# A change to a kernel

A Trainium2 kernel in raw Bass. Each change is traced through the code before it is run; then its result is given, and at the end why.

## The inputs

From the reference program:

~~~python
kernel_name = 'mk_decoder_preln_d2_seqx_r4_569f78'
~~~

The reference program's inputs, by name, type and shape:

~~~text
x: float32 [8, 256, 256]
ctx_2048: float32 [8, 256, 512]
mask_BxS2_fk1: float32 [8, 256]
mask_BxS2_if0: int32 [8, 256]
L0_attn_W_alpha_w: float32 [256, 256]
L0_attn_W_alpha_b: float32 [256]
L0_attn_W_B_w: float32 [256, 256]
L0_attn_W_B_b: float32 [256]
L0_attn_W_C_w: float32 [256, 256]
L0_attn_W_C_b: float32 [256]
L0_attn_D_param: float32 [256]
L0_attn_ln_w: float32 [256]
L0_attn_ln_b: float32 [256]
L0_xattn_W_src: float32 [512, 512]
L0_xattn_b_src: float32 [512]
L0_xattn_W_tgt: float32 [256, 256]
L0_xattn_b_tgt: float32 [256]
L0_xattn_W_out: float32 [256, 512]
L0_xattn_b_out: float32 [256]
L0_ffn_Wg: float32 [256, 8]
L0_ffn_W1: float32 [8, 256, 352]
L0_ffn_W2: float32 [8, 256, 352]
L0_ffn_W3: float32 [8, 352, 256]
L0_ffn_Ws1: float32 [256, 704]
L0_ffn_Ws2: float32 [256, 704]
L0_ffn_Ws3: float32 [704, 256]
L1_attn_W_query: float32 [16, 256, 16]
L1_attn_W_key: float32 [16, 256, 16]
L1_attn_W_val: float32 [16, 256, 16]
L1_attn_W_out: float32 [16, 16, 256]
L1_xattn_W_in: float32 [256, 256]
L1_xattn_b_in: float32 [256]
L1_xattn_g_res: float32 [256]
L1_xattn_g_init: float32 [512]
L1_ffn_clip_x: float32 [1]
L1_ffn_clip_down: float32 [1]
L1_ffn_w_gate: float32 [704, 256]
L1_ffn_w_up: float32 [704, 256]
L1_ffn_w_down: float32 [256, 704]
~~~

## The kernel

This version passes the check below. Parts that the changes do not touch are left out, as marked.

~~~python
from contextlib import ExitStack
import numpy as np
import concourse.bass as bass
from concourse import mybir
F32, F16, BF16, I32 = mybir.dt.float32, mybir.dt.float16, mybir.dt.bfloat16, mybir.dt.int32
ALU = mybir.AluOpType
ACT = mybir.ActivationFunctionType
AX = mybir.AxisListType.X
ds = bass.ds
P = 128
B, S, D, CD = 8, 256, 256, 512
T = B * S
NT = T // P
BLK = 512
NB = T // BLK
# ... lines 16 to 34 left out
NEW = 2 * KD * H + NHC * D
# ... lines 36 to 44 left out
def wait(eng, sem, count):
    if not (isinstance(count, int) and count <= 0):
        eng.wait_ge(sem, count)
# ... lines 48 to 52 left out
def prepare(nc, k, a):
    with ExitStack() as ctx:
# ... lines 55 to 57 left out
        high = ctx.enter_context(nc.semaphore("w_high"))
        low = ctx.enter_context(nc.semaphore("w_low"))
# ... lines 60 to 73 left out
        def _(act):
            for i, (lo, hi) in enumerate(zip(cuts, cuts[1:])):
                act.wait_ge(w_in[i], 16)
                nc.scalar.activation(k.sw[0][:, lo:hi], stage[:, lo:hi], ACT.Copy, scale=WS).then_inc(high, 1)
        @block.vector
        def _(dve):
            nc.vector.memset(k.ones[:], 1.0)
            nc.vector.memset(k.ones16[:], 1.0)
            for i, (lo, hi) in enumerate(zip(cuts, cuts[1:])):
                dve.wait_ge(high, i + 1)
                nc.vector.scalar_tensor_tensor(k.sw[1][:, lo:hi], stage[:, lo:hi], WS, k.sw[0][:, lo:hi],
                                               ALU.mult, ALU.subtract).then_inc(low, 1)
        @block.gpsimd
        def _(pool):
# ... lines 88 to 90 left out
            nc.gpsimd.affine_select(out=k.ident[:], in_=k.ident[:], compare_op=ALU.not_equal, fill=1.0,
# ... lines 92 to 94 left out
def layer_stats(nc, k, tag, ctx, second):
    sem = lambda n: ctx.enter_context(nc.semaphore(f"{tag}_{n}"))
    k.s_stats, k.s_aggr, k.s_rstd, k.s_fac = sem("stats"), sem("aggr"), sem("rstd"), sem("fac")
    def dve_part(dve):
        with dve.Fori(0, NT) as t:
            nc.vector.bn_stats(k.st[:, ds(t, 1), :], k.X[:, ds(t, 1), :]).then_inc(k.s_stats, 1)
# ... lines 101 to 121 left out
def normalise(nc, k, tag, second=False, w=None, b=None):
    with ExitStack() as ctx:
        sem = lambda n: ctx.enter_context(nc.semaphore(f"{tag}_{n}"))
        xn = ctx.enter_context(nc.sbuf_tensor(f"{tag}_xn", [P, NT, D], F32))
        full = ctx.enter_context(nc.sbuf_tensor(f"{tag}_full", [P, 2, KD, BLK], F32))
        dve_stats, pool_stats = layer_stats(nc, k, tag, ctx, second)
        s_xn, s_turned, s_full, s_high, s_low = sem("xn"), sem("turned"), sem("full"), sem("high"), sem("low")
        block = ctx.enter_context(nc.Block())
        @block.vector
        def _(dve):
            dve_stats(dve)
            dve.wait_ge(k.s_fac, 1)
            with dve.Fori(0, NT) as t:
                nc.vector.tensor_scalar(xn[:, ds(t, 1), :], k.X[:, ds(t, 1), :], k.mv[:, ds(t, 1), 0],
                                        k.fac[:, ds(t, 1)], ALU.subtract, ALU.mult).then_inc(s_xn, 1)
            for i in range(NB):
                dve.wait_ge(s_high, i + 1)
                nc.vector.tensor_tensor(k.nT[1][:, :, i * BLK:(i + 1) * BLK], full[:, i % 2],
                                        k.nT[0][:, :, i * BLK:(i + 1) * BLK], ALU.subtract).then_inc(s_low, 1)
# ... lines 141 to 155 left out
        def _(act):
            for i in range(NB):
                if i >= 2:
                    act.wait_ge(s_low, i - 1)
# ... lines 160 to 165 left out
                nc.scalar.activation(k.nT[0][:, :, i * BLK:(i + 1) * BLK], full[:, i % 2], ACT.Copy).then_inc(s_high, 1)
def ssm(nc, k):
    with ExitStack() as ctx:
        sb = lambda n, s, d=F32: ctx.enter_context(nc.sbuf_tensor("ssm_" + n, s, d))
        sem = lambda n: ctx.enter_context(nc.semaphore("ssm_" + n))
# ... lines 171 to 173 left out
        s_au, s_evac, s_scan, s_high, s_low = sem("au"), sem("evac"), sem("scan"), sem("high"), sem("low")
        s_y, s_n1, s_x, s_res = sem("y"), sem("n1"), sem("x"), sem("res")
# ... lines 176 to 178 left out
        def _(pe):
            def alpha_u(i):
                wait(pe, s_evac, 4 * i)
                for m, (name, _, _, _) in enumerate(AU):
                    for c in range(KD):
                        n = 0
                        for kc in range(KD):
                            for pw, px in PASSES:
                                mm = nc.tensor.matmul(k.ps[:, 2 * m + c, :],
                                                      weight(k, name, kc, pw)[:, c * P:(c + 1) * P],
                                                      k.nT[px][:, kc, ds(i * BLK, BLK)],
# ... lines 190 to 192 left out
            def y(i):
                pe.wait_ge(s_low, i + 1)
                wait(pe, s_x, TB * i)
                for j in range(TB):
                    n = 0
                    for kc in range(KD):
                        for ph, pw in PASSES:
                            mm = nc.tensor.matmul(k.ps[:, 4 + j, 0:D], h_split[ph][:, kc, ds(i * BLK + j * P, P)],
# ... lines 201 to 211 left out
        def _(act):
            with act.Fori(0, NB) as i:
                for m, (_, bias, fn, dst) in enumerate(AU):
                    for c in range(KD):
                        act.wait_ge(s_au, 4 * i + 2 * m + c + 1)
                        nc.scalar.activation(dst[:, c, ds(i * BLK, BLK)], k.ps[:, 2 * m + c, :], fn,
                                             scale=1.0 / WS, bias=k.vec[:, bias + c:bias + c + 1]).then_inc(s_evac, 1)
        @block.gpsimd
        def _(pool):
            with pool.Fori(0, NB) as i:
                cols = ds(i * BLK, BLK)
                pool.wait_ge(s_scan, 4 * i + 4)
                nc.gpsimd.tensor_copy(h_split[0][:, :, cols], h[:, :, cols]).then_inc(s_high, 1)
                pool.wait_ge(s_high, i + 1)
                nc.gpsimd.tensor_tensor(h_split[1][:, :, cols], h[:, :, cols], h_split[0][:, :, cols],
                                        ALU.subtract).then_inc(s_low, 1)
        @block.vector
        def _(dve):
            def scans(i):
                dve.wait_ge(s_evac, 4 * i + 4)
                for c in range(KD):
                    for b in range(BLK // S):
                        cols = ds(i * BLK + b * S, S)
                        nc.vector.tensor_tensor_scan(h[:, c, cols], alpha[:, c, cols], u[:, c, cols], 0.0,
                                                     ALU.mult, ALU.add).then_inc(s_scan, 1)
            def residual(i):
                for j in range(TB):
                    t = ds(i * TB + j, 1)
# ... lines 240 to 245 left out
                    nc.vector.tensor_tensor(res[:, 0, :], res[:, 1, :], k.X[:, ds(n, 1), :], ALU.add).then_inc(s_res, 1)
# ... lines 247 to 250 left out
                    nc.vector.scalar_tensor_tensor(k.X[:, ds(n, 1), :], k.ps[:, 4 + j, 0:D], 1.0 / WS, res[:, 1, :],
# ... lines 252 to 263 left out
def cross_project(nc, k, a, A):
    with ExitStack() as ctx:
        sb = lambda n, s, d=F32: ctx.enter_context(nc.sbuf_tensor("xp_" + n, s, d))
        sem = lambda n: ctx.enter_context(nc.semaphore("xp_" + n))
# ... lines 268 to 271 left out
        masked = sb("masked", [P, 2, BLK])
# ... lines 273 to 276 left out
        s_ctx = [sem("ctx0"), sem("ctx1")]
        s_mask, s_ch, s_cl, s_qk, s_biased, s_masked = sem("mask"), sem("ch"), sem("cl"), sem("qk"), sem("biased"), sem("masked")
        s_high, s_low, s_v, s_vt, s_vm, s_o, s_x = (sem(n) for n in ("high", "low", "v", "vt", "vm", "o", "x"))
        s_out = [sem(f"out{m}") for m in range(4)]
        s_neg, s_negout, s_xb, s_fill = sem("neg"), sem("negout"), sem("xb"), sem("fill")
# ... lines 282 to 297 left out
        def _(pe):
            def two_blocks(ii):
                for s in range(2):
                    i = 2 * ii + s
                    for m, (name, c, _) in enumerate(UNITS):
# ... lines 303 to 305 left out
                        for kc in range(KD if name == "tgt" else KC):
                            src = (lambda p: k.nT[p][:, kc, ds(i * BLK, BLK)]) if name == "tgt" else \
# ... lines 308 to 310 left out
                        mm.then_inc(s_qk, 1)
                    for j in range(TB):
# ... lines 313 to 316 left out
                        mm.then_inc(s_v, 1)
                        wait(pe, s_x, TB * i + j - 1)
                        for kc in range(KD):
                            mm = three_pass(nc, k.ps[:, 4 + j % 2, 0:D], lambda p: k.nT[p][:, kc, ds(i * BLK + j * P, P)],
                                            lambda p: weight(k, "o", kc, p), kc == 0, kc == KD - 1)
                        mm.then_inc(s_o, 1)
            peeled(pe, NB // 2, two_blocks)
        @block.scalar
        def _(act):
            for i in range(NB):
                act.wait_ge(s_ctx[i % 2], 16 * (i // 2 + 1))
                if i >= 2:
                    act.wait_ge(s_v, TB * (i - 1))
                nc.scalar.activation(ctx_h[:, i % 2], ctx_in[:, i % 2], ACT.Copy).then_inc(s_ch, 1)
                for m, (_, _, v) in enumerate(UNITS):
                    n = 4 * i + m
                    act.wait_ge(s_qk, n + 1)
                    if n >= 2:
                        act.wait_ge(s_masked, n - 1)
                    nc.scalar.activation(biased[:, n % 2, :], k.ps[:, m % 2, :], ACT.Identity, scale=1.0 / WS,
                                         bias=k.vec[:, v:v + 1]).then_inc(s_biased, 1)
                    act.wait_ge(s_masked, n + 1)
                    if n >= 4:
                        act.wait_ge(s_out[m], 32 * i)
                    nc.scalar.activation(qk_h[:, m, :], masked[:, n % 2, :], ACT.Copy).then_inc(s_high, 1)
                for m in range(4):
                    act.wait_ge(s_low, 4 * i + m + 1)
                    for p, part in enumerate((qk_h, qk_l)):
                        act.dma_start(A.rows_of(k.xqk, m, p)[:, :, i * BLK:(i + 1) * BLK], part[:, m, :]).then_inc(s_out[m], 16)
            for m in range(4):
                act.wait_ge(s_out[m], 32 * NB)
        @block.vector
        def _(dve):
            dve.wait_ge(s_mask, 48)
            nc.vector.tensor_scalar(negm[:], negm[:], 0.0, NEG, ALU.is_equal, ALU.mult).then_inc(s_neg, 1)
            dve.wait_ge(s_neg, 1)
            nc.vector.tensor_copy(negh[:], negm[:]).then_inc(s_neg, 1)
            for i in range(NB):
                for m in range(4):
                    n = 4 * i + m
                    dve.wait_ge(s_biased, n + 1)
                    if n >= 2:
                        dve.wait_ge(s_low, n - 1)
                    nc.vector.tensor_tensor(masked[:, n % 2, :], biased[:, n % 2, :], mask_row[:, i * BLK:(i + 1) * BLK],
                                            ALU.mult).then_inc(s_masked, 1)
                for j in range(TB):
                    n = TB * i + j
                    dve.wait_ge(s_v, n + 1)
                    if n >= 2:
                        dve.wait_ge(s_vm, n - 1)
                    nc.vector.scalar_tensor_tensor(vtmp[:, n % 2, :], k.ps[:, 2 + j % 2, 0:D], 1.0 / WS, k.rows[:, R_BV, :],
                                                   ALU.mult, ALU.add).then_inc(s_vt, 1)
                    dve.wait_ge(s_xb, n + 1)
                    dve.wait_ge(s_o, n + 1)
                    nc.vector.scalar_tensor_tensor(k.X[:, n, :], k.ps[:, 4 + j % 2, 0:D], 1.0 / WS, k.X[:, n, :],
                                                   ALU.mult, ALU.add).then_inc(s_x, 1)
        @block.gpsimd
        def _(pool):
            A.fill(nc, pool, s_fill)
            for i in range(NB):
                pool.wait_ge(s_ch, i + 1)
                nc.gpsimd.tensor_tensor(ctx_l[:, i % 2], ctx_in[:, i % 2], ctx_h[:, i % 2], ALU.subtract).then_inc(s_cl, 1)
                for j in range(TB):
                    n = TB * i + j
                    nc.gpsimd.tensor_tensor(k.X[:, n, :], k.X[:, n, :], k.rows[:, R_BO, :], ALU.add).then_inc(s_xb, 1)
                for m in range(4):
                    n = 4 * i + m
                    pool.wait_ge(s_high, n + 1)
                    nc.gpsimd.tensor_tensor(qk_l[:, m, :], masked[:, n % 2, :], qk_h[:, m, :], ALU.subtract).then_inc(s_low, 1)
                for j in range(TB):
                    n = TB * i + j
                    pool.wait_ge(s_vt, n + 1)
                    nc.gpsimd.tensor_scalar(k.V[:, n, :], vtmp[:, n % 2, :], k.mask_col[:, n:n + 1], None, ALU.mult).then_inc(s_vm, 1)
class Heads:
    def __init__(self, nc, k, ctx, tag, heads, dim, masked):
        sb = lambda n, s, d=F32: ctx.enter_context(nc.sbuf_tensor(tag + n, s, d))
        self.tag, self.heads, self.dim, self.masked = tag, heads, dim, masked
        self.top = 96 if masked else 64
        self.shift = self.top + 1
        self.groups = heads // 4
        self.units = 2 * self.groups
        self.wide = S if dim < 32 else 2 * S
        self.Q, self.K = sb("Q", [P, NSLOT * heads, S], F16), sb("K", [P, NSLOT * heads, S], F16)
        self.V = sb("Vb", [P, 2, 2, heads * 32])
    def rows_of(self, qk, m, part):
# ... lines 402 to 414 stand in the diff
def over_batches(eng, step):
    step(0, 0)
    step(1, 1)
    with eng.Fori(1, B // 2 - 1) as i:
        step(2 * i, 0)
        step(2 * i + 1, 1)
    step(B - 2, 0)
    step(B - 1, 1)
def attention(nc, k, A, qk, wname, wk0, negmask):
    tag, heads, dim, top, shift = A.tag, A.heads, A.dim, A.top, A.shift
    Q, K, V, G, UN = A.Q, A.K, A.V, A.groups, A.units
    MU = 2 * UN
    HALF = UN // 2
    NC = G * S
    scale = float(dim) ** -0.5
    loads = 5 if negmask is not None else 4
    den_row = 0 if dim == 32 else dim
    with ExitStack() as ctx:
        sb = lambda n, s, d=F32: ctx.enter_context(nc.sbuf_tensor(tag + n, s, d))
        sem = lambda n: ctx.enter_context(nc.semaphore(tag + n))
        pT = sb("pT", [P, 2, 4 * S])
        nmx = sb("nmx", [P, 2, 2, heads])
        nmT = sb("nmT", [heads, 2, S], F16)
        sums = sb("sums", [P, 2, A.wide // S, NC])
        den, rec = sb("den", [P, heads * S // P]), sb("rec", [P, heads * S // P])
        rec_d = nc.dram_tensor(tag + "rec_d", (4, NC), F32, kind="Internal").ap()
        recb = sb("recb", [P, NC])
        o = sb("o", [P, NC])
        oh, ol = sb("oh", [P, NC], F16), sb("ol", [P, NC], F16)
        s_load, s_nmin = [sem("load0"), sem("load1")], [sem("nmin0"), sem("nmin1")]
        s_v, s_mx, s_red, s_turn, s_nmT = (sem(n) for n in ("v", "mx", "red", "turn", "nmT"))
        s_st, s_exp, s_pv, s_sum, s_rec, s_o, s_oh, s_ol, s_out, s_x = (sem(n) for n in ("st", "exp", "pv", "sum", "rec", "o", "oh", "ol", "out", "x"))
        s_den, s_recw, s_recr = (sem(n) for n in ("den", "recw", "recr"))
        block = ctx.enter_context(nc.Block())
        @block.sync
        def _(sp):
            def load(b, s):
                sl = (b % NSLOT) * heads
                cols = b * S
                if not isinstance(b, int):
                    sl, cols = sp.snap(sl), sp.snap(cols)
                wait(sp, s_pv, UN * (b - NSLOT + 1))
                for dst, row, src, lo, hi in ((Q, 0, 0, 0, 2), (Q, 2 * dim, 0, 0, 1), (K, 0, 1, 0, 1), (K, dim, 1, 0, 2)):
                    sp.dma_start(dst[row:row + (hi - lo) * dim, ds(sl, heads), :],
                                 qk[src, :, lo * dim:hi * dim, ds(cols, S)].rearrange("h r t -> r h t")).then_inc(s_load[s], 16)
                if negmask is not None:
                    sp.dma_start(K[top:top + 1, ds(sl, heads), :],
                                 negmask[ds(b, 1), :].rearrange("o (h s) -> o h s", h=1).to_broadcast([1, heads, S])).then_inc(s_load[s], 16)
            def maxima(b, s):
                sl = (b % NSLOT) * heads
                if not isinstance(b, int):
                    sl = sp.snap(sl)
                sp.wait_ge(s_nmT, b + 1)
                sp.dma_start(Q[shift:shift + 1, ds(sl, heads), :], nmT[:, s, :]).then_inc(s_nmin[s], 16)
            def gather(b, s):
                sp.wait_ge(s_sum, G * b + G)
                sp.dma_start(den[:], sums[den_row:P:32, s, A.wide // S - 1, :].rearrange("j (a e) -> j a e", a=32)).then_inc(s_den, 16)
            def scatter(b):
                sp.wait_ge(s_rec, b + 1)
                wait(sp, s_o, b)
                sp.dma_start(rec_d.rearrange("j (a e) -> (j a) e", a=32), rec[:]).then_inc(s_recw, 16)
                sp.wait_ge(s_recw, 16 * b + 16)
                sp.dma_start(recb[:], rec_d.rearrange("j (o c) -> j o c", o=1).to_broadcast([4, 32, NC])).then_inc(s_recr, 16)
            def step(b, s):
                if has(b, after=2):
                    load(b + 2, s)
                if has(b, before=1):
                    gather(b - 1, 1 - s)
                if has(b, after=1):
                    maxima(b + 1, 1 - s)
                if has(b, before=1):
                    scatter(b - 1)
            load(0, 0)
            load(1, 1)
            maxima(0, 0)
            over_batches(sp, step)
            gather(B - 1, 1)
            scatter(B - 1)
        @block.gpsimd
        def _(pool):
            def values(b, s):
                wait(pool, s_pv, UN * (b - 1))
                nc.gpsimd.tensor_copy(V[:, s].rearrange("p c (h d) -> p c h d", d=32)[:, :, :, 0:dim],
                                      k.V[:, ds(2 * b, 2), :].rearrange("p c (h d) -> p c h d", d=dim)).then_inc(s_v, 1)
            def low(b):
                pool.wait_ge(s_oh, b + 1)
                nc.gpsimd.tensor_tensor(ol[:], o[:], oh[:], ALU.subtract).then_inc(s_ol, 1)
            def step(b, s):
                if has(b, after=1):
                    values(b + 1, 1 - s)
                if has(b, before=2):
                    low(b - 2)
            values(0, 0)
            over_batches(pool, step)
            low(B - 2)
            low(B - 1)
        @block.tensor
        def _(pe):
            slot_regs = [pe.alloc_register(f"{tag}slot{r}") for r in range(3)]
            def slot_of(b, r):
                sl = (b % NSLOT) * heads
# ... lines 516 to 518 left out
                return pe.snap(slot_regs[r], min_val=0, max_val=(NSLOT - 1) * heads)
            def max_unit(b, sl, m):
                tc, hp = m // (heads // 2), m % (heads // 2)
                wait(pe, s_red, MU * b + m - 1)
                for e in range(2):
                    mm = nc.tensor.matmul(k.ps[:, m % 2, e * S:(e + 1) * S], Q[0:top + 1, ds(sl + (2 * hp + e), 1), tc * P:(tc + 1) * P],
                                          K[0:top + 1, ds(sl + (2 * hp + e), 1), :], start=True, stop=True)
                mm.then_inc(s_mx, 1)
            def turn(b, s):
                pe.wait_ge(s_red, MU * b + MU)
                wait(pe, s_x, b - 3)
                for tc in range(2):
                    mm = nc.tensor.transpose(k.ps[0:heads, 7, tc * P:(tc + 1) * P], nmx[:, s, tc, :], k.ident[:])
                mm.then_inc(s_turn, 1)
            def scores(b, sl, u):
                g, c = u // 2, u % 2
                wait(pe, s_exp, UN * b + u - 1)
                for j in range(4):
                    mm = nc.tensor.matmul(k.ps[:, 2 + 2 * (u % 2) + j // 2, (j % 2) * S:(j % 2 + 1) * S],
                                          K[0:shift + 1, ds(sl + (4 * g + j), 1), c * P:(c + 1) * P], Q[0:shift + 1, ds(sl + (4 * g + j), 1), :], start=True, stop=True)
                mm.then_inc(s_st, 1)
            def weigh(b, s, u):
# ... lines 541 to 544 left out
                for what in range(A.wide // S):
                    for j in range(4):
                        h = 4 * g + j
                        lhs = V[:, s, c, 32 * h:32 * h + 32] if what == 0 else k.ones[:, :]
# ... lines 549 to 563 left out
            def step(b, s):
                pe.wait_ge(s_nmin[s], 8 * b + 16 - 8 * s)
                pe.wait_ge(s_v, b + 1)
# ... lines 567 to 589 left out
            for m in range(UN):
                max_unit(1, heads, m)
# ... lines 592 to 597 left out
        @block.scalar
        def _(act):
            def turned(b, s):
                act.wait_ge(s_turn, b + 1)
                if has(b, before=2):
                    act.wait_ge(s_nmin[s], 8 * b - 8 * s)
                nc.scalar.activation(nmT[:, s, :], k.ps[0:heads, 7, 0:S], ACT.Copy).then_inc(s_nmT, 1)
            def high(b):
                act.wait_ge(s_o, b + 1)
                wait(act, s_out, b)
                nc.scalar.activation(oh[:], o[:], ACT.Copy).then_inc(s_oh, 1)
            def step(b, s):
                for u in range(UN):
                    wait(act, s_pv, UN * b + u - 1)
                    act.wait_ge(s_st, UN * b + u + 1)
                    nc.scalar.activation(pT[:, u % 2, :].rearrange("p (b c) -> p b c", b=2),
                                         k.ps[:, 2 + 2 * (u % 2):4 + 2 * (u % 2), :], ACT.Exp, scale=scale).then_inc(s_exp, 1)
                    if u == HALF and has(b, after=1):
                        turned(b + 1, 1 - s)
                    if u == 1 and has(b, before=2):
                        high(b - 2)
            turned(0, 0)
            over_batches(act, step)
            high(B - 2)
            high(B - 1)
        @block.vector
        def _(dve):
            def reduce(b, s, m):
                tc, hp = m // (heads // 2), m % (heads // 2)
                dve.wait_ge(s_mx, MU * b + m + 1)
                if m == 0 and has(b, before=2):
                    dve.wait_ge(s_turn, b - 1)
                nc.vector.tensor_reduce(nmx[:, s, tc, 2 * hp:2 * hp + 2],
                                        k.ps[:, m % 2, :].rearrange("p (e s) -> p e s", e=2), AX, ALU.max,
                                        negate=True).then_inc(s_red, 1)
            def collect(b, s, g):
                if g == 0:
                    wait(dve, s_o, b - 1)
                dve.wait_ge(s_pv, UN * b + 2 * g + 2)
                nc.vector.tensor_copy(sums[:, s, :, g * S:(g + 1) * S], k.ps[:, 6, 0:A.wide].rearrange("p (w s) -> p w s", s=S)).then_inc(s_sum, 1)
            def invert(b):
                dve.wait_ge(s_den, 16 * b + 16)
                wait(dve, s_recw, 16 * b)
                nc.vector.reciprocal(rec[:], den[:]).then_inc(s_rec, 1)
            def divide(b, s):
                dve.wait_ge(s_recr, 16 * b + 16)
                wait(dve, s_ol, b)
                nc.vector.tensor_tensor(o[:], sums[:, s, 0, :], recb[:], ALU.mult).then_inc(s_o, 1)
            def residual(b):
                dve.wait_ge(s_out, b + 1)
                nc.vector.scalar_tensor_tensor(k.X[:, ds(2 * b, 2), :], k.ps[:, 7, :].rearrange("p (c d) -> p c d", c=2),
                                               1.0 / WS, k.X[:, ds(2 * b, 2), :], ALU.mult, ALU.add).then_inc(s_x, 1)
            def step(b, s):
                for u in range(UN):
                    if u < HALF and has(b, after=1):
                        for e in range(2):
                            reduce(b + 1, 1 - s, UN + 2 * u + e)
                    if u >= HALF and has(b, after=2):
                        for e in range(2):
                            reduce(b + 2, s, 2 * (u - HALF) + e)
                    if u == UN - 1 and has(b, before=2):
                        residual(b - 2)
                    if u % 2 == 1:
                        collect(b, s, u // 2)
                    if u == 0 and has(b, before=2):
                        divide(b - 2, s)
                    if u == HALF and has(b, before=1):
                        invert(b - 1)
            for m in range(MU):
                reduce(0, 0, m)
            for m in range(UN):
                reduce(1, 1, m)
            over_batches(dve, step)
            divide(B - 2, 0)
            invert(B - 1)
            residual(B - 2)
            divide(B - 1, 1)
            residual(B - 1)
def self_project(nc, k, A):
    with ExitStack() as ctx:
# ... lines 678 to 684 stand in the diff
        def _(pe):
            def one_block(i):
                for m, (name, c) in enumerate((("q", 0), ("q", 1), ("k", 0), ("k", 1))):
                    wait(pe, s_low, 4 * i)
                    for kc in range(KD):
                        mm = three_pass(nc, k.ps[:, m, :], lambda p: weight(k, name, kc, p)[:, c * P:(c + 1) * P],
                                        lambda p: k.nT[p][:, kc, ds(i * BLK, BLK)], kc == 0, kc == KD - 1)
                    mm.then_inc(s_qk, 1)
                for j in range(TB):
                    wait(pe, s_vout, TB * i)
                    for kc in range(KD):
                        mm = three_pass(nc, k.ps[:, 4 + j, 0:D], lambda p: k.nT[p][:, kc, ds(i * BLK + j * P, P)],
                                        lambda p: weight(k, "v", kc, p), kc == 0, kc == KD - 1)
                    mm.then_inc(s_v, 1)
            peeled(pe, NB, one_block)
        @block.scalar
        def _(act):
            def one_block(i):
                for m in range(4):
                    act.wait_ge(s_qk, 4 * i + m + 1)
                    wait(act, s_out[m], 32 * i)
                    nc.scalar.activation(qk_h[:, m, :], k.ps[:, m, :], ACT.Copy, scale=1.0 / WS).then_inc(s_high, 1)
                for j in range(TB):
                    act.wait_ge(s_v, TB * i + j + 1)
                    nc.scalar.activation(k.V[:, ds(i * TB + j, 1), :], k.ps[:, 4 + j, 0:D], ACT.Copy,
                                         scale=1.0 / WS).then_inc(s_vout, 1)
            peeled(act, NB, one_block)
        @block.vector
        def _(dve):
            with dve.Fori(0, NB) as i:
                for m in range(4):
# ... lines 716 to 721 stand in the diff
        @block.sync
        def _(sp):
            with sp.Fori(0, NB) as i:
                for m in range(4):
                    sp.wait_ge(s_low, 4 * i + m + 1)
                    for p, part in enumerate((qk_h, qk_l)):
                        sp.dma_start(A.rows_of(k.mqk, m, p)[:, :, ds(i * BLK, BLK)], part[:, m, :]).then_inc(s_out[m], 16)
            for m in range(4):
                sp.wait_ge(s_out[m], 32 * NB)
def route(nc, k):
    with ExitStack() as ctx:
        sb = lambda n, s, d=F32: ctx.enter_context(nc.sbuf_tensor("rt_" + n, s, d))
        sem = lambda n: ctx.enter_context(nc.semaphore("rt_" + n))
        L, m1, d, ex = sb("L", [P, NT, E]), sb("m1", [P, NT]), sb("d", [P, NT, E]), sb("ex", [P, NT, E])
        gt, eq, rank = sb("gt", [P, NT, E, E]), sb("eq", [P, NT, E, E]), sb("rank", [P, NT, E])
        before = sb("before", [P, E, E])
        s_l, s_step, s_ex, s_before = sem("logits"), sem("step"), sem("ex"), sem("before")
        block = ctx.enter_context(nc.Block())
        @block.gpsimd
        def _(pool):
            nc.gpsimd.memset(before[:], 1.0).then_inc(s_before, 1)
            pool.wait_ge(s_before, 1)
            nc.gpsimd.affine_select(out=before[:], in_=before[:], compare_op=ALU.is_gt, fill=0.0, base=0,
                                    pattern=[[1, E], [-1, E]], channel_multiplier=0).then_inc(s_before, 1)
        @block.tensor
        def _(pe):
            for t in range(NT):
                for kc in range(KD):
                    mm = three_pass(nc, k.ps[:, 0, t * E:(t + 1) * E], lambda p: k.nT[p][:, kc, t * P:(t + 1) * P],
                                    lambda p: weight(k, "g", kc, p), kc == 0, kc == KD - 1)
            mm.then_inc(s_l, 1)
        @block.scalar
        def _(act):
            act.wait_ge(s_step, 3)
            nc.scalar.activation(ex[:], d[:], ACT.Exp).then_inc(s_ex, 1)
        @block.vector
        def _(dve):
            step = [0]
            def then(ins):
                step[0] += 1
                ins.then_inc(s_step, 1)
                dve.wait_ge(s_step, step[0])
            def of(x, kind):
                v = x.rearrange("p t (e o) -> p t e o", o=1) if kind == "e" else x.rearrange("p t (o j) -> p t o j", o=1)
                return v.to_broadcast([P, NT, E, E])
            dve.wait_ge(s_l, 1)
            then(nc.vector.tensor_scalar(L[:], k.ps[:, 0, 0:NT * E].rearrange("p (t e) -> p t e", e=E), 1.0 / WS, None, ALU.mult))
            then(nc.vector.tensor_reduce(m1[:], L[:], AX, ALU.max))
            then(nc.vector.tensor_tensor(d[:], L[:], m1[:].rearrange("p (t o) -> p t o", o=1).to_broadcast([P, NT, E]), ALU.subtract))
            then(nc.vector.tensor_tensor(gt[:], of(L[:], "j"), of(L[:], "e"), ALU.is_gt))
            then(nc.vector.tensor_tensor(eq[:], of(L[:], "j"), of(L[:], "e"), ALU.is_equal))
            dve.wait_ge(s_before, 2)
            bb = before[:].rearrange("p (o e) j -> p o e j", o=1).to_broadcast([P, NT, E, E])
            then(nc.vector.tensor_tensor(eq[:], eq[:], bb, ALU.mult))
            then(nc.vector.tensor_tensor(gt[:], gt[:], eq[:], ALU.add))
            then(nc.vector.tensor_reduce(rank[:], gt[:], AX, ALU.add))
            then(nc.vector.tensor_scalar(rank[:], rank[:], 1.5, 1.0 / (WS * WS), ALU.is_lt, ALU.mult))
            dve.wait_ge(s_ex, 1)
            then(nc.vector.tensor_tensor(d[:], ex[:], rank[:], ALU.mult))
            then(nc.vector.tensor_reduce(m1[:], d[:], AX, ALU.add))
            then(nc.vector.tensor_scalar(m1[:], m1[:], WS * WS, None, ALU.mult))
            then(nc.vector.reciprocal(m1[:], m1[:]))
            then(nc.vector.tensor_tensor(k.wexp[:, :, 0:E], d[:], m1[:].rearrange("p (t o) -> p t o", o=1).to_broadcast([P, NT, E]), ALU.mult))
            then(nc.vector.memset(k.wexp[:, :, E:EA], 1.0 / (WS * WS)))
def expert_ffn(nc, k, a):
    NS = NB * EA
    with ExitStack() as ctx:
        sb = lambda n, s, d=F32: ctx.enter_context(nc.sbuf_tensor("ex_" + n, s, d))
        sem = lambda n: ctx.enter_context(nc.semaphore("ex_" + n))
        stage = sb("stage", [P, 2, NEW])
        wh, wl = sb("wh", [P, 2 * NEW], F16), sb("wl", [P, 2 * NEW], F16)
        gate, hid = sb("gate", [P, 2, BLK]), sb("hid", [P, 2, BLK])
        hh, hl = sb("hh", [P, 2, NHC, BLK], F16), sb("hl", [P, 2, NHC, BLK], F16)
        s_gu, s_gate, s_hid, s_high, s_low, s_y, s_x = (sem(n) for n in ("gu", "gate", "hid", "high", "low", "y", "x"))
        s_win, s_wh, s_wl = [sem("win0"), sem("win1")], sem("wh"), sem("wl")
        block = ctx.enter_context(nc.Block())
        @block.sync
        def _(sp):
            def load(e, s):
                sp.dma_start(stage[:, s, :], a["mw"][:, ds(e * NEW, NEW)]).then_inc(s_win[s], 16)
# ... lines 802 to 808 left out
        def _(pe):
            def gate_up(n, s):
                e, cols = n // NB, (n % NB) * BLK
                slot = (e % 2) * NEW
                if not isinstance(n, int):
                    e, cols, slot = pe.snap(e), pe.snap(cols), pe.snap(slot)
                pe.wait_ge(s_wl, e + 1)
                for c, (lo, w) in enumerate(HCH):
                    wait(pe, s_hid, NHC * n + c - 1)
                    for g in range(2):
                        for kc in range(KD):
                            mm = three_pass(nc, k.ps[0:w, 2 * ((s + c) % 2) + g, :],
                                            lambda p: (wh, wl)[p][:, ds(slot + ((g * KD + kc) * H + lo), w)],
                                            lambda p: k.nT[p][:, kc, ds(cols, BLK)], kc == 0, kc == KD - 1)
                    mm.then_inc(s_gu, 1)
            def down(n, s):
                slot = ((n // NB) % 2) * NEW
                if not isinstance(n, int):
                    slot = pe.snap(slot)
                pe.wait_ge(s_low, NHC * n + NHC)
                for j in range(TB):
                    wait(pe, s_x, TB * n - TB + j + 1)
                    for c, (_, w) in enumerate(HCH):
                        mm = three_pass(nc, k.ps[:, 4 + j, 0:D], lambda p: (hh, hl)[p][0:w, s, c, j * P:(j + 1) * P],
                                        lambda p: (wh, wl)[p][0:w, ds(slot + (2 * KD * H + c * D), D)], c == 0, c == NHC - 1)
# ... lines 834 to 844 left out
        def _(act):
# ... lines 846 to 852 left out
            def one_step(n, s, first):
                for c, (_, w) in enumerate(HCH):
# ... lines 855 to 860 left out
                    nc.scalar.activation(hh[0:w, s, c, :], hid[0:w, q, :], ACT.Copy).then_inc(s_high, 1)
# ... lines 862 to 873 left out
        def _(pool):
            with pool.Fori(0, NS // 2) as i:
                for s in range(2):
                    for c, (_, w) in enumerate(HCH):
                        pool.wait_ge(s_high, 2 * NHC * i + NHC * s + c + 1)
                        nc.gpsimd.tensor_tensor(hl[0:w, s, c, :], hid[0:w, (s + c) % 2, :], hh[0:w, s, c, :],
                                                ALU.subtract).then_inc(s_low, 1)
        @block.vector
        def _(dve):
# ... lines 883 to 886 left out
            def hidden(n, s):
                for c, (_, w) in enumerate(HCH):
                    q = (s + c) % 2
                    wait(dve, s_low, NHC * n + c - 1)
                    dve.wait_ge(s_gate, NHC * n + c + 1)
                    nc.vector.tensor_tensor(hid[0:w, q, :], k.ps[0:w, 2 * q + 1, :], gate[0:w, q, :], ALU.mult).then_inc(s_hid, 1)
            def add(n, e, b):
                for j in range(TB):
                    t = b * TB + j
                    dve.wait_ge(s_y, TB * n + j + 1)
                    nc.vector.scalar_tensor_tensor(k.X[:, t, :], k.ps[:, 4 + j, 0:D], k.wexp[:, t, ds(e, 1)],
# ... lines 898 to 913 left out
def cross_attention(nc, k, a):
    normalise(nc, k, "n1")
    with ExitStack() as ctx:
        A = Heads(nc, k, ctx, "xa", 8, 32, True)
        cross_project(nc, k, a, A)
        attention(nc, k, A, k.xqk, "o", KD, k.negmask)
# ... lines 920 to 923 left out
def self_attention(nc, k, a):
    normalise(nc, k, "n3")
    with ExitStack() as ctx:
        A = Heads(nc, k, ctx, "ma", 16, 16, False)
        self_project(nc, k, A)
        attention(nc, k, A, k.mqk, "mo", 0, None)
def depool(nc, k, a):
    normalise(nc, k, "n4", second=True, w=V_GRES)
    with ExitStack() as ctx:
        sb = lambda n, s, d=F32: ctx.enter_context(nc.sbuf_tensor("dp_" + n, s, d))
        sem = lambda n: ctx.enter_context(nc.semaphore("dp_" + n))
# ... lines 935 to 943 left out
        s_patch, s_cx, s_step, s_turn, s_ss, s_rs = (sem(n) for n in ("patch", "cx", "step", "turn", "ss", "rs"))
        s_hit, s_cnt, s_arg, s_M, s_u, s_y, s_x, s_bin, s_mark = (sem(n) for n in ("hit", "cnt", "arg", "M", "u", "y", "x", "bin", "mark"))
# ... lines 946 to 1063 left out
def quant_ffn(nc, k, a, out):
    NQ = len(QCH)
    RMAX = bass.bass_isa.ReduceOp.max
    with ExitStack() as outer:
# ... lines 1068 to 1077 left out
        with ExitStack() as ctx:
            sb = lambda n, s, d=F32: ctx.enter_context(nc.sbuf_tensor("q1_" + n, s, d))
            sem = lambda n: ctx.enter_context(nc.semaphore("q1_" + n))
# ... lines 1081 to 1083 left out
            s_w, s_step, s_scale, s_row, s_pmax, s_gmax, s_sig = (sem(n) for n in ("w", "step", "scale", "row", "pmax", "gmax", "sig"))
            s_wq, s_xq, s_tw, s_evac, s_rowin = (sem(n) for n in ("wq", "xq", "tw", "evac", "rowin"))
            s_xevac, s_tx = sem("xevac"), sem("tx")
# ... lines 1087 to 1180 left out
        with ExitStack() as ctx:
            sem = lambda n: ctx.enter_context(nc.semaphore("q2_" + n))
            gate = ctx.enter_context(nc.sbuf_tensor("q2_gate", [P, 2, BLK], F32))
            s_gu, s_gate, s_h, s_max = sem("gu"), sem("gate"), sem("h"), sem("max")
            block = ctx.enter_context(nc.Block())
            @block.tensor
            def _(pe):
                def one_block(i):
                    for c, (lo, w) in enumerate(QCH):
                        pair = 2 * (c % 2)
                        wait(pe, s_h, NQ * i + c - 1)
                        for m in range(2):
                            for kc in range(KD):
                                mm = nc.tensor.matmul(k.ps[0:w, pair + m, :], wguT[:, m, kc, lo:lo + w],
                                                      xqT[:, kc, ds(i * BLK, BLK)], start=kc == 0, stop=kc == KD - 1)
# ... lines 1196 to 1207 left out
            def _(dve):
                nc.vector.memset(hmax[:], 0.0).then_inc(s_max, 1)
                dve.wait_ge(s_max, 1)
                with dve.Fori(0, NB) as i:
                    for c, (lo, w) in enumerate(QCH):
                        dve.wait_ge(s_gate, NQ * i + c + 1)
                        nc.vector.scalar_tensor_tensor(hF[0:w, c, ds(i * BLK, BLK)], k.ps[0:w, 2 * (c % 2) + 1, :], wsc[0:w, NQ + c:NQ + c + 1],
                                                       gate[0:w, c % 2, :], ALU.mult, ALU.mult).then_inc(s_h, 1)
                        dve.wait_ge(s_h, NQ * i + c + 1)
                        nc.vector.tensor_reduce(hmax[0:w, ds(NQ * i + c, 1)], hF[0:w, c, ds(i * BLK, BLK)], AX, ALU.max,
                                                apply_absolute_value=True).then_inc(s_max, 1)
        with ExitStack() as ctx:
            sem = lambda n: ctx.enter_context(nc.semaphore("q3_" + n))
# ... lines 1221 to 1223 left out
            s_pmax, s_gmax, s_step, s_rnd, s_clip, s_hq, s_y, s_t, s_out = (sem(n) for n in ("pmax", "gmax", "step", "rnd", "clip", "hq", "y", "t", "out"))
            s_res = sem("res")
# ... lines 1226 to 1279 left out
def build(nc, a, out, stop=None):
    with ExitStack() as ctx:
        def sb(name, shape, dt=F32):
            return ctx.enter_context(nc.sbuf_tensor(name, shape, dt))
# ... lines 1284 to 1292 left out
        k.V = sb("V", [P, NT, D])
# ... lines 1294 to 1306 left out
        with nc.semaphore("first") as f:
# ... lines 1308 to 1319 left out
        for name, stage in stages:
            stage()
            if name == stop and name != "ffn":
                with nc.semaphore("dbg") as s, nc.Block() as block:
# ... lines 1324 to 1328 left out
def lay_out(i):
# ... lines 1330 to 1334 left out
    heads = lambda w: w.transpose(1, 0, 2).reshape(D, D)
    mo = np.zeros((16, 32, D), f)
    mo[:, :16] = g["L1_attn_W_out"]
    sw = np.concatenate([chunks(w) for w in (
        g["L0_attn_W_alpha_w"].T, g["L0_attn_W_B_w"].T, g["L0_attn_W_C_w"].T,
        g["L0_xattn_W_src"].T, g["L0_xattn_W_tgt"].T, g["L0_xattn_W_out"].T,
        heads(g["L1_attn_W_query"]), heads(g["L1_attn_W_key"]), heads(g["L1_attn_W_val"]),
# ... lines 1342 to 1379 left out
~~~

## The check

Each version is built for the chip and then run in the instruction-level simulator with its race detector on. The run must end, and the outputs must be finite and agree with the reference within bounds. A version can fail by a data race, a semaphore race, a deadlock, NaN or inf, wrong values, a read of memory that it has not written, or a refusal by the build. The simulator fills memory that was never written with NaN and refuses most reads of bytes that still belong to an earlier tile.

## Change 1, to the kernel above

~~~diff
--- before.py
+++ after.py
@@ -402,13 +402,14 @@
         n = P // self.dim
         return qk[m // 2, (m % 2) * n:(m % 2 + 1) * n, part * self.dim:(part + 1) * self.dim, :]
     def fill(self, nc, pool, filled):
-        fills = ([(self.Q[96:P, :, :], 1.0), (self.K[96:P, :, :], 1.0)] if self.masked else
-                 [(self.Q[:], 0.0), (self.K[0:64, :, :], 0.0), (self.K[64:P, :, :], 1.0)])
-        if self.dim < 32:
-            fills.append((self.V[:], 1.0))
+        fills = [(self.Q[96:P], 1.0), (self.K[96:P], 1.0)] if self.masked else [(self.Q[:], 0.0), (self.V[:], 1.0)]
         for n, (where, value) in enumerate(fills):
             nc.gpsimd.memset(where, value).then_inc(filled, 1)
             pool.wait_ge(filled, n + 1)
+    def fill_slot(self, nc, slot, filled):
+        cols = ds(slot * self.heads, self.heads)
+        nc.vector.memset(self.K[0:64, cols, :], 0.0).then_inc(filled, 1)
+        nc.vector.memset(self.K[64:P, cols, :], 1.0).then_inc(filled, 1)
 NSLOT = 4
 def has(b, before=0, after=0):
     return not isinstance(b, int) or (b >= before and b + after < B)
@@ -678,7 +679,8 @@
         sem = lambda n: ctx.enter_context(nc.semaphore("mp_" + n))
         qk_h = ctx.enter_context(nc.sbuf_tensor("mp_qk_h", [P, 4, BLK], F16))
         qk_l = ctx.enter_context(nc.sbuf_tensor("mp_qk_l", [P, 4, BLK], F16))
-        s_qk, s_high, s_low, s_v, s_vout, s_fill = sem("qk"), sem("high"), sem("low"), sem("v"), sem("vout"), sem("fill")
+        s_qk, s_high, s_low, s_v, s_vout = (sem(n) for n in ("qk", "high", "low", "v", "vout"))
+        s_fill, s_fill_k = sem("fill"), sem("fill_k")
         s_out = [sem(f"out{m}") for m in range(4)]
         block = ctx.enter_context(nc.Block())
         @block.tensor
@@ -716,6 +718,7 @@
                     dve.wait_ge(s_high, 4 * i + m + 1)
                     nc.vector.scalar_tensor_tensor(qk_l[:, m, :], k.ps[:, m, :], 1.0 / WS, qk_h[:, m, :],
                                                    ALU.mult, ALU.subtract).then_inc(s_low, 1)
+                A.fill_slot(nc, i, s_fill_k)
         @block.gpsimd
         def _(pool):
             A.fill(nc, pool, s_fill)
~~~

### Trace

1. Hunks in order.
   - `Heads.fill`: for the unmasked case the list becomes `[(self.Q[:], 0.0), (self.V[:], 1.0)]`. The masked case keeps rows 96:P of Q and K at 1.0, written with shorter indices.
   - New `fill_slot`: two DVE memsets on K, rows 0:64 and 64:P, over head columns `ds(slot * self.heads, self.heads)`, each adding 1 to the passed semaphore.
   - `self_project` semaphores: same names as before, plus `s_fill_k` ("mp_fill_k").
   - DVE body of `self_project`: `A.fill_slot(nc, i, s_fill_k)` after the `for m` loop.

2. Masked case of `fill`. `Heads(nc, k, ctx, "xa", 8, 32, True)` has dim 32, so the old code never appended V. Old and new lists both hold Q[96:P] and K[96:P] at 1.0. Indexing a tensor with fewer indices than it has dimensions also occurs in `ctx_h[:, i % 2]`. Cross attention therefore sees the same bytes, and `pool.wait_ge(filled, n + 1)` counts 1, 2.

3. Unmasked case of `fill`. `Heads(nc, k, ctx, "ma", 16, 16, False)` has dim 16. The old list was Q, K low, K high, V. The new one is Q, V, with waits for 1 and 2 on `s_fill`. Only the pool increments that semaphore, so both waits are met. The printed attention code waits on no fill semaphore, since its own are created under `tag`. K now depends wholly on `fill_slot`.

4. Does the loop cover all of K? The call stands at the indentation of `for m`, inside `with dve.Fori(0, NB) as i` and outside `for m`. T = 8 * 256 = 2048, BLK = 512, NB = 4. K is `[P, NSLOT * heads, S]` with NSLOT = 4 and heads = 16, which is 64 head columns.
   - i = 0: columns 0:16.
   - i = 1: columns 16:32.
   - i = 2: columns 32:48.
   - i = 3: columns 48:64, ending exactly at 64.

   Rows 0:64 and 64:128 cover all partitions. NB and NSLOT are both 4, so no slot is missed and none is out of bounds. `NSLOT` being defined below the class is harmless, because it is looked up when the code runs.

5. Does attention get the constants it needs? With dim 16, top = 64 and shift = 65.
   - The loads write K rows 0:16 and 16:48, and Q rows 0:32 and 32:48.
   - Matmuls read rows 0:65 in `max_unit` and 0:66 in `scores`. Rows 48:64 of K are 0.0 from the memset, and Q is 0.0 there.
   - Row 64: K is 1.0 and Q is 0.0, so it contributes zero. Row 65: K is 1.0, and Q receives `nmT` through `maxima`.

   The values match the old fill. V's ones beyond `0:dim` still serve the denominator row, because V is filled in the same block.

6. Operands. `slot * self.heads` is i * 16 on a DVE loop value. `ds(i * BLK, BLK)` is used directly in other Fori bodies, and the DVE scan code uses `ds(i * BLK + b * S, S)`. The destination is SBUF F16, 64 partitions from 0 or 64, with 16 * 256 = 4096 contiguous elements per partition. The step between partitions sits in dim 0. VectorE may write SBUF, and the narrow-write restriction concerns PSUM. The start offset i * 16 * 256 * 2 = 8192 * i bytes is aligned to two bytes. 0.0 and 1.0 are exact in F16.

7. Neighbours on DVE. Before the memsets come four `scalar_tensor_tensor` instructions that read `k.ps[:, m, :]` and `qk_h` and write `qk_l`. None touches K. The next iteration's first one does not touch K either. The two memsets write disjoint partitions, and different trips write disjoint columns, so there is no same-engine hazard. A memset has no inputs and `scalar_tensor_tensor` has one PSUM and one SBUF input. The quadrant hang that the Trainium skill describes on its VectorE page needs two SBUF tensor inputs, so it does not arise.

8. Who else touches K in this block? The pool writes Q and V, ACT writes `qk_h` and `k.V`, SP sends `qk_h` and `qk_l` to DRAM, and PE reads weights and nT. None touches A.K. Could the new tile's bytes have a late owner from `normalise`, whose `xn` and `full` were released? That use lies in an earlier Block, and the old pool memset had to cross the same boundary.

9. Suspicion: the old K memsets were each followed by `pool.wait_ge(filled, n + 1)`, while the new ones have no wait at all. Attention's SP queue issues `load(0, 0)` into K slot 0 and `load(1, 1)` into slot 1, and slot 3 is loaded during step(1, 1). Is the final memset, slot 3 rows 64:P, finished before attention reads it, and are slots 0 and 1 finished before the DMA overwrites rows 0:48?
   - For slots 0 and 1, order can come from the end of the `nc.Block()`. The Trainium skill does not describe that construct's exit.
   - The passing code shows that it orders compute completion. In `normalise`, the last DVE subtract into `k.nT[1]` for i = 3 increments `s_low` to 4, while ACT's highest wait is `s_low >= 2` at i = 3. `self_project` PE then reads `k.nT[p]` for both parts up to block 3, with no semaphore from the earlier block.
   - `s_vout` is another instance: its last ACT writes of `k.V` have no printed wait in the block, yet attention's pool copies `k.V`.

   A DVE write unwaited at the end of one Block and read by another engine in the next is exactly the new pattern. By contrast, DMAs are waited for explicitly (`sp.wait_ge(s_out[m], 32 * NB)`). The K memsets are engine instructions and fall on the covered side.

10. Semaphore count. `s_fill_k` ends at 8, with increments from one engine and no waits. No wait can be met by the wrong increment. It is released at scope exit, as `s_vout` is with a value of 16. One more semaphore brings this scope to 11: qk, high, low, v, vout, fill, fill_k and four out. `attention` holds more than that in its own scope, so the peak is set elsewhere.

11. Deadlock. The memsets wait on nothing. They delay the next trip's `s_low` increments, on which PE waits at `wait(pe, s_low, 4 * i)`. After trip i, `s_low` stands at 4 * (i + 1) regardless of the memsets, so the chain qk, high, low, out still advances. PSUM banks are untouched by the change.

12. Weighing. Coverage closes with 4 trips against 4 slots, values are unchanged, operands are legal and no wait was relied on elsewhere. The riskiest new access is the last DVE memset of K slot 3 against attention's matmuls. It is ordered by the Block's end, the boundary that `normalise` already relies on for `k.nT[1]`. The forecast is a pass.

Verdict before the run: it passes the check (chance of passing: 92 in 100).

### Result

The version passed the check.

## Why change 1 passed

A near version failed with a semaphore race:

~~~text
SemaphoreRace: Pool (I-6678) waits for semaphore $223 mp_fill >= 1, which can be met by Pool (I-6676) (incremented it to 1) and also by DVE (I-6656) (incremented it to 2), DVE (I-6665) (incremented it to 3): on hardware the wait may pass after either.
~~~

From that version to this one:

~~~diff
--- before.py
+++ after.py
@@ -680,5 +680,6 @@
         qk_h = ctx.enter_context(nc.sbuf_tensor("mp_qk_h", [P, 4, BLK], F16))
         qk_l = ctx.enter_context(nc.sbuf_tensor("mp_qk_l", [P, 4, BLK], F16))
-        s_qk, s_high, s_low, s_v, s_vout, s_fill = sem("qk"), sem("high"), sem("low"), sem("v"), sem("vout"), sem("fill")
+        s_qk, s_high, s_low, s_v, s_vout = (sem(n) for n in ("qk", "high", "low", "v", "vout"))
+        s_fill, s_fill_k = sem("fill"), sem("fill_k")
         s_out = [sem(f"out{m}") for m in range(4)]
         block = ctx.enter_context(nc.Block())
@@ -718,5 +719,5 @@
                     nc.vector.scalar_tensor_tensor(qk_l[:, m, :], k.ps[:, m, :], 1.0 / WS, qk_h[:, m, :],
                                                    ALU.mult, ALU.subtract).then_inc(s_low, 1)
-                A.fill_slot(nc, i, s_fill)
+                A.fill_slot(nc, i, s_fill_k)
         @block.gpsimd
         def _(pool):
~~~

`fill` follows each pool memset with `pool.wait_ge(filled, n + 1)`, so in `self_project` the pool waits for 1 and then 2 on `s_fill`. These waits mean "this memset is done" only if every other increment of that semaphore is ordered after the wait or after the increments that the wait counts.

The new DVE `fill_slot` adds two increments a trip, 8 over the four trips, with nothing ordering them against the pool's. The line that keeps the counts clean is `A.fill_slot(nc, i, s_fill_k)`.

The near version passed `s_fill` there. Its message shows the pool's wait for `mp_fill >= 1` open to the pool's own increment to 1 and to DVE increments to 2 and 3. The two versions differ only in that argument and in the creation of `s_fill_k`. The deciding rule, from the message, is that an increment which a wait does not count, but which can meet it in place of one that it does, must be ordered after that wait or after the increments that it counts.

`s_fill_k` has no wait. K's readers and DMAs come in `attention`, after this Block, like the readers of `k.V`, whose last `s_vout` increments nobody in the block waits for. The simulator accepted that boundary; its exit code is not printed. The fills themselves are complete: four trips of 16 head columns cover K's 64.

On a chip. No chip run of this version is shown, and a pass in the simulator leaves that open.

The trace in hindsight. The forecast was right. Steps 3 and 10 decided it: `s_fill` is incremented by the pool alone, and `s_fill_k` has 8 increments from DVE and no wait. Step 9 inferred the ordering at the Block's end from passing code, and the `normalise` part of that inference had left-out lines beside it. The run settles, for the simulator only, that the unwaited K memsets are ordered before attention's accesses, and that the build accepts the DVE memset at a loop-value slot. Step 12 named the Block boundary as the riskiest access and did not name the shared counter that broke the near version, although steps 3 and 10 had closed it.

To carry over. When part of a fill moves to another engine, check that its increments do not go to a semaphore whose exact counts the first engine still waits on, unless they are ordered after those waits or after the increments that those waits count; then check what orders the moved writes before the next stage's accesses.
